# A change to a kernel

A Trainium2 kernel in raw Bass for eight cores. Each change is traced through the code before it is run; then its result is given, and at the end why.

## The inputs

From the reference program:

~~~python
kernel_name = 'mk_cond_resid_d1_seqx_r2_372cbf'
_drawn_inputs = setup_inputs
def setup_inputs(seed: int=0):
    np.random.seed(seed)
    _w = jnp.asarray
    def _rec_inputs():
        import jax
        import jax.numpy as jnp
        _rk = jax.random.key(seed)
        x = -0.0003929 + 0.9999 * jax.random.normal(jax.random.fold_in(_rk, 1), (128, 128, 512), jnp.float32)
        _lenS = 128 - jax.random.randint(jax.random.fold_in(_rk, 7), (128,), 0, max(1, 128 // 4) + 1, jnp.int32)
        _lenS2 = 128 - jax.random.randint(jax.random.fold_in(_rk, 8), (128,), 0, max(1, 128 // 4) + 1, jnp.int32)
        cond_1024 = 0.00782532 + 1.00527 * jax.random.normal(jax.random.fold_in(_rk, 11), (128, 512), jnp.float32)
        return (x, cond_1024)
    x, cond_1024 = _rec_inputs()
    def _L0_cond_setup():
        import jax, jax.numpy as jnp
        import numpy as np
        EPS = 1e-08
        key = jax.random.key(seed)
        ks = jax.random.split(key, 8)
        B, S, D, H = (8, 1024, 512, 512)
        scale = 1.0 / np.sqrt(D)
        return {'input_seq': jax.random.normal(ks[0], (B, S, D), dtype=jnp.float32), 'initial_hidden': jax.random.normal(ks[1], (B, H), dtype=jnp.float32), 'W_f': jax.random.normal(ks[2], (H, D), dtype=jnp.float32) * scale, 'b_f': jnp.zeros((H,), dtype=jnp.float32), 'W_i': jax.random.normal(ks[3], (H, D), dtype=jnp.float32) * scale, 'b_i': jnp.zeros((H,), dtype=jnp.float32), 'W_h': jax.random.normal(ks[4], (H, D), dtype=jnp.float32) * scale, 'b_h': jnp.zeros((H,), dtype=jnp.float32)}
    _L0_cond_all = _L0_cond_setup()
    _L0_cond_in = {k: v for k, v in _L0_cond_all.items() if k in ('W_f', 'b_f', 'W_i', 'b_i', 'W_h', 'b_h')}
    del _L0_cond_all
    return {'x': x, 'cond_1024': cond_1024, 'L0_cond_W_f': _L0_cond_in['W_f'], 'L0_cond_b_f': _L0_cond_in['b_f'], 'L0_cond_W_i': _L0_cond_in['W_i'], 'L0_cond_b_i': _L0_cond_in['b_i'], 'L0_cond_W_h': _L0_cond_in['W_h'], 'L0_cond_b_h': _L0_cond_in['b_h']}
def setup_inputs(seed=0):
    import zlib
    import numpy as np
    out = dict(_drawn_inputs(seed))
    spreads = {'L0_cond_b_f': (0.0, 2.0), 'L0_cond_b_i': (0.0, 2.0), 'L0_cond_b_h': (0.0, 2.0)}
    factors = {'L0_cond_W_f': 3.734, 'L0_cond_W_i': 3.713}
    for name, (base, spread) in spreads.items():
        noise = np.random.default_rng([zlib.crc32(name.encode()), seed]).standard_normal(out[name].shape)
        drawn = base * np.exp(spread * noise) if base else spread * noise
        out[name] = jnp.asarray(drawn.astype(out[name].dtype))
    for name, factor in factors.items():
        out[name] = (out[name] * factor).astype(out[name].dtype)
    return out
~~~

## The kernel

This version passes the check below.

~~~python
from contextlib import ExitStack
import numpy as np
import concourse.bass as bass
import concourse.mybir as mybir
from concourse.bass_utils import run_bass_kernel_spmd
P = 128
F32 = mybir.dt.float32
F32R = mybir.dt.float32r
BF16 = mybir.dt.bfloat16
ALU = mybir.AluOpType
ACT = mybir.ActivationFunctionType
CORES = 8
BATCH, TIME, DIM = 128, 128, 512
HIDDEN = 512
CORE_BATCH = BATCH // CORES
GB = 4
GROUPS = CORE_BATCH // GB
TOK = GB * TIME
KC = DIM // P
HC = HIDDEN // P
UNITS = GROUPS * HC
PAIRS = UNITS // 2
GROUP_PAIRS = HC // 2
W_CHUNKS = 3 * KC
PAD = TIME + 1
ROW = GB * PAD
BANKS = 8
X_SLOTS = 3
WEIGHT_SLOTS = 6
WARM_UPS = 12
EPS = 1e-8
FORGET, INPUT, CAND = range(3)
GATES = (FORGET, INPUT)
assert TIME == P and TOK == 512 and KC == HC == GB == 4 and DIM == HIDDEN
def build(nc, x, w_gates, w_cand, bias_in, cond_in, out):
    ctx = ExitStack()
    with ctx:
        def sb(name, shape, dt=F32):
            return ctx.enter_context(nc.sbuf_tensor(name, shape, dt))
        def sem(name):
            return ctx.enter_context(nc.semaphore(name))
        x_tile = sb("x_tile", [P, 2, KC, TOK])
        x_high = sb("x_high", [P, X_SLOTS, KC, TOK], F32R)
        x_low = sb("x_low", [P, X_SLOTS, KC, TOK], F32R)
        wg_high = sb("wg_high", [P, GROUP_PAIRS, KC, 4 * P], F32R)
        wg_low = sb("wg_low", [P, GROUP_PAIRS, KC, 4 * P], F32R)
        wc_high = sb("wc_high", [P, GROUP_PAIRS, KC, 2 * P], F32R)
        wc_low = sb("wc_low", [P, GROUP_PAIRS, KC, 2 * P], F32R)
        forget = sb("forget", [P, 2, 2, TOK])
        total = sb("total", [P, 2, 2, TOK])
        weight = sb("weight", [P, WEIGHT_SLOTS, 2, TOK])
        retain = sb("retain", [P, 2, 2, ROW])
        left = sb("left", [P, 2, ROW])
        decay = sb("decay", [P, 2, 2, ROW])
        info = sb("info", [P, 2, 2, ROW])
        start_at = sb("start_at", [P, 2, ROW])
        ones_at = sb("ones_at", [P, 2, ROW])
        keep = sb("keep", [P, 2, ROW])
        eps = sb("eps", [P, 1])
        cond = sb("cond", [P, HC, CORE_BATCH])
        bias = sb("bias", [P, 3, HC])
        logit_bank = [
            ctx.enter_context(nc.psum_tensor(f"logits{n}", [P, TOK], F32)) for n in range(BANKS)
        ]
        first_x_loaded = [sem(f"first_x_loaded{c}") for c in range(KC)]
        x_loaded = [None] + [sem(f"x_loaded{g}") for g in range(1, GROUPS)]
        w_loaded = [sem(f"w_loaded{n}") for n in range(W_CHUNKS)]
        bias_loaded = sem("bias_loaded")
        cond_loaded = sem("cond_loaded")
        out_begun = [sem(f"out_begun{g}") for g in range(GROUPS)]
        base_added = [sem(f"base_added{k}") for k in range(PAIRS)]
        info_added = [sem(f"info_added{k}") for k in range(PAIRS)]
        last_added = sem("last_added")
        consts_ready = sem("consts_ready")
        start_ready = sem("start_ready")
        x_high_ready = sem("x_high_ready")
        x_low_ready = sem("x_low_ready")
        w_high_ready = sem("w_high_ready")
        w_low_ready = sem("w_low_ready")
        logits_ready = sem("logits_ready")
        gates_ready = sem("gates_ready")
        gate_sum_ready = sem("gate_sum_ready")
        log_sum_ready = sem("log_sum_ready")
        recip_ready = sem("recip_ready")
        forget_normed = sem("forget_normed")
        input_normed = sem("input_normed")
        retain_ready = sem("retain_ready")
        decay_ready = sem("decay_ready")
        left_ready = sem("left_ready")
        weight_ready = sem("weight_ready")
        cand_gated = sem("cand_gated")
        info_summed = sem("info_summed")
        last = PAIRS - 1
        order = []
        EARLY_AT, EARLY = 4, (0, 1)
        for k in range(PAIRS):
            order += [(u, kind) for u in (2 * k, 2 * k + 1) for kind in GATES]
            if k == EARLY_AT:
                order += [(u, CAND) for j in EARLY for u in (2 * j, 2 * j + 1)]
        order += [(u, CAND) for j in range(PAIRS) if j not in EARLY for u in (2 * j, 2 * j + 1)]
        place = {tile: n for n, tile in enumerate(order)}
        def bank_of(u, kind):
            return logit_bank[place[u, kind] % BANKS]
        def group_of(u):
            return divmod(u, HC)
        def flat(t):
            return t.rearrange("p j s -> p (j s)")
        def padded(t):
            return flat(t).rearrange("p (b s) -> p b s", s=PAD)[:, :, 1:PAD]
        def plain(t):
            return flat(t).rearrange("p (b s) -> p b s", s=TIME)
        def pads(t):
            return flat(t).rearrange("p (b s) -> p b s", s=PAD)[:, :, 0:1]
        def cand_part(t, n):
            q, c = divmod(2 * n, KC)
            return t[:, q, c : c + 2, :].rearrange("p c n -> p (c n)")
        raw = [t[:, s, j, :] for t in (forget, total, weight) for s in range(2) for j in range(2)]
        W_TILES = [
            (wg_high[:, n // KC, n % KC, :], wg_low[:, n // KC, n % KC, :], raw[n]) for n in range(2 * KC)
        ] + [(cand_part(wc_high, n), cand_part(wc_low, n), raw[2 * KC + n]) for n in range(KC)]
        def w_source(n):
            return w_gates[n // KC, n % KC] if n < 2 * KC else w_cand[n - 2 * KC]
        def x_split(g):
            return KC + g
        block = ctx.enter_context(nc.Block())
        @block.sync
        def _(sp):
            for c in range(KC):
                sp.dma_start(x_tile[:, 0, c, :], x[0, :, c, :]).then_inc(first_x_loaded[c], 16)
            for n in range(KC, W_CHUNKS):
                sp.dma_start(W_TILES[n][2], w_source(n)).then_inc(w_loaded[n], 16)
                if n == KC:
                    sp.dma_start(bias[:, :, :], bias_in).then_inc(bias_loaded, 16)
            sp.dma_start(cond[:, :, :], cond_in).then_inc(cond_loaded, 16)
            sp.dma_start(x_tile[:, 1, :, :], x[1]).then_inc(x_loaded[1], 16)
            def begin_out(g):
                to = out[g].rearrange("p h (b s) -> p (h b) s", s=PAD)[:, :, 1:PAD]
                of = x[g].rearrange("p h (b s) -> p (h b) s", s=TIME)
                sp.dma_start(to, of).then_inc(out_begun[g], 16)
            begin_out(0)
            for g in range(2, GROUPS):
                sp.wait_ge(x_high_ready, x_split(g - 2))
                sp.wait_ge(x_low_ready, x_split(g - 2))
                sp.dma_start(x_tile[:, g % 2, :, :], x[g]).then_inc(x_loaded[g], 16)
                begin_out(g - 1)
            begin_out(GROUPS - 1)
            for k in range(PAIRS):
                sp.wait_ge(base_added[k], 16)
            for k in range(PAIRS - 1):
                sp.wait_ge(info_added[k], 16)
            sp.wait_ge(info_added[last], 16)
            sp.wait_ge(last_added, 16)
        @block.gpsimd
        def _(pool):
            def pad_start(k):
                g, q = divmod(k, GROUP_PAIRS)
                if k == 0:
                    pool.wait_ge(cond_loaded, 16)
                    pool.wait_ge(consts_ready, 5)
                else:
                    pool.wait_ge(decay_ready, k)
                nc.gpsimd.tensor_copy(
                    start_at[:, :, :].rearrange("p j (b s) -> p j b s", s=PAD)[:, :, :, 0],
                    cond[:, 2 * q : 2 * q + 2, g * GB : (g + 1) * GB],
                ).then_inc(start_ready, 1)
            def add_base(k):
                g, q = divmod(k, GROUP_PAIRS)
                pool.wait_ge(decay_ready, k + 1)
                pool.wait_ge(out_begun[g], 16)
                pool.dma_start(
                    out[g, :, 2 * q : 2 * q + 2, :], decay[:, k % 2, :, :], accum_op=ALU.add
                ).then_inc(base_added[k], 16)
            def add_info(k):
                g, q = divmod(k, GROUP_PAIRS)
                pool.wait_ge(info_summed, k + 1)
                pool.wait_ge(base_added[k], 16)
                pool.dma_start(
                    out[g, :, 2 * q : 2 * q + 2, :], info[:, k % 2, :, :], accum_op=ALU.add
                ).then_inc(info_added[k], 16)
            def add_last(j):
                g, q = divmod(last, GROUP_PAIRS)
                pool.wait_ge(info_summed, last + j + 1)
                pool.wait_ge(base_added[last], 16)
                pool.dma_start(
                    out[g, :, 2 * q + j, :], info[:, last % 2, j, :], accum_op=ALU.add
                ).then_inc((info_added[last], last_added)[j], 16)
            nc.gpsimd.memset(eps[:, :], EPS).then_inc(consts_ready, 1)
            nc.gpsimd.memset(keep[:, :, :], 1.0).then_inc(consts_ready, 1)
            nc.gpsimd.memset(ones_at[:, :, :], 0.0).then_inc(consts_ready, 1)
            nc.gpsimd.memset(start_at[:, :, :], 0.0).then_inc(consts_ready, 1)
            nc.gpsimd.memset(
                retain[:, :, :, :].rearrange("p k j (b s) -> p (k j b) s", s=PAD)[:, :, 0:1], 0.0
            ).then_inc(consts_ready, 1)
            nc.gpsimd.memset(
                info[:, :, :, :].rearrange("p k j (b s) -> p (k j b) s", s=PAD)[:, :, 0:1], 0.0
            ).then_inc(consts_ready, 1)
            pool.wait_ge(consts_ready, 3)
            nc.gpsimd.memset(pads(keep[:, :, :]), 0.0).then_inc(consts_ready, 1)
            nc.gpsimd.memset(pads(ones_at[:, :, :]), 1.0).then_inc(consts_ready, 1)
            for k in range(PAIRS):
                pad_start(k)
                add_base(k)
                if k == EARLY_AT:
                    for j in EARLY:
                        add_info(j)
            for k in range(len(EARLY), last):
                add_info(k)
            for j in range(2):
                add_last(j)
        @block.scalar
        def _(act):
            def split_high(c):
                act.wait_ge(first_x_loaded[c], 16)
                nc.scalar.copy(x_high[:, 0, c, :], x_tile[:, 0, c, :]).then_inc(x_high_ready, 1)
            def split_group(g):
                act.wait_ge(x_loaded[g], 16)
                if g >= X_SLOTS:
                    act.wait_ge(logits_ready, place[(g - X_SLOTS) * HC + HC - 1, CAND] + 1)
                nc.scalar.copy(
                    x_high[:, g % X_SLOTS, :, :].rearrange("p c t -> p (c t)"),
                    x_tile[:, g % 2, :, :].rearrange("p c t -> p (c t)"),
                ).then_inc(x_high_ready, 1)
            def weights_high(n):
                high, _, rows = W_TILES[n]
                act.wait_ge(w_loaded[n], 16)
                nc.scalar.copy(high, rows).then_inc(w_high_ready, 1)
            def gates(k, j):
                u = 2 * k + j
                h = u % HC
                for kind in GATES:
                    act.wait_ge(logits_ready, place[u, kind] + 1)
                    to = forget[:, k % 2, j, :] if kind == FORGET else weight[:, k % WEIGHT_SLOTS, j, :]
                    nc.scalar.activation(
                        to, bank_of(u, kind)[:, :], ACT.Sigmoid, bias=bias[:, kind, h : h + 1]
                    ).then_inc(gates_ready, 1)
            def recip(k):
                t = flat(total[:, k % 2, :, :])
                act.wait_ge(gate_sum_ready, k + 1)
                nc.scalar.activation(t, t, ACT.Ln, bias=eps[:, 0:1]).then_inc(log_sum_ready, 1)
                act.wait_ge(log_sum_ready, k + 1)
                nc.scalar.activation(t, t, ACT.Exp, scale=-1.0).then_inc(recip_ready, 1)
            def retained(k):
                act.wait_ge(forget_normed, k + 1)
                if k >= 2:
                    act.wait_ge(decay_ready, k - 1)
                    act.wait_ge(left_ready, k - 1)
                nc.scalar.activation(
                    padded(retain[:, k % 2, :, :]), plain(forget[:, k % 2, :, :]), ACT.Identity, bias=eps[:, 0:1]
                ).then_inc(retain_ready, 1)
            def load_sigmoid():
                nc.scalar.preload_act_table_set("sigmoid_and_others")
            def load_log():
                nc.scalar.preload_act_table_set("natural_log_exp_and_others")
            for n in range(KC):
                act.dma_start(W_TILES[n][2], w_source(n)).then_inc(w_loaded[n], 16)
            load_sigmoid()
            for c in range(KC):
                split_high(c)
                weights_high(c)
            for n in range(KC, W_CHUNKS):
                weights_high(n)
            act.wait_ge(bias_loaded, 16)
            act.wait_ge(consts_ready, 8)
            act.wait_ge(w_low_ready, W_CHUNKS)
            gates(0, 0)
            gates(0, 1)
            load_log()
            split_group(1)
            recip(0)
            for k in range(PAIRS - 1):
                load_sigmoid()
                if k + 1 >= WEIGHT_SLOTS:
                    act.wait_ge(cand_gated, 2 * (k + 1 - WEIGHT_SLOTS) + 2)
                gates(k + 1, 0)
                retained(k)
                gates(k + 1, 1)
                load_log()
                if k in (1, 3):
                    split_group((k + 3) // 2)
                recip(k + 1)
            retained(last)
        @block.vector
        def _(dve):
            def first_low(c):
                dve.wait_ge(x_high_ready, c + 1)
                nc.vector.tensor_tensor(
                    x_low[:, 0, c, :], x_tile[:, 0, c, :], x_high.bitcast(F32)[:, 0, c, :], ALU.subtract
                ).then_inc(x_low_ready, 1)
            def group_low(g):
                dve.wait_ge(x_high_ready, x_split(g))
                nc.vector.tensor_tensor(
                    x_low[:, g % X_SLOTS, :, :].rearrange("p c t -> p (c t)"),
                    x_tile[:, g % 2, :, :].rearrange("p c t -> p (c t)"),
                    x_high.bitcast(F32)[:, g % X_SLOTS, :, :].rearrange("p c t -> p (c t)"),
                    ALU.subtract,
                ).then_inc(x_low_ready, 1)
            def weights_low(n):
                high, low, rows = W_TILES[n]
                dve.wait_ge(w_high_ready, n + 1)
                nc.vector.tensor_tensor(low, rows, high.bitcast(F32), ALU.subtract).then_inc(w_low_ready, 1)
            def sum_gates(k):
                dve.wait_ge(gates_ready, 4 * k + 4)
                if k >= 2:
                    dve.wait_ge(input_normed, k - 1)
                nc.vector.tensor_tensor(
                    flat(total[:, k % 2, :, :]),
                    flat(forget[:, k % 2, :, :]),
                    flat(weight[:, k % WEIGHT_SLOTS, :, :]),
                    ALU.add,
                ).then_inc(gate_sum_ready, 1)
            def norm_forget(k):
                dve.wait_ge(recip_ready, k + 1)
                t = flat(forget[:, k % 2, :, :])
                nc.vector.tensor_tensor(t, t, flat(total[:, k % 2, :, :]), ALU.mult).then_inc(forget_normed, 1)
            def norm_input(k):
                dve.wait_ge(recip_ready, k + 1)
                t = flat(weight[:, k % WEIGHT_SLOTS, :, :])
                nc.vector.tensor_tensor(t, t, flat(total[:, k % 2, :, :]), ALU.mult).then_inc(input_normed, 1)
            def decay_base(k):
                dve.wait_ge(retain_ready, k + 1)
                dve.wait_ge(start_ready, k + 1)
                if k >= 2:
                    dve.wait_ge(base_added[k - 2], 16)
                nc.vector.tensor_tensor_scan(
                    flat(decay[:, k % 2, :, :]), flat(retain[:, k % 2, :, :]), flat(start_at[:, :, :]),
                    0.0, ALU.mult, ALU.add,
                ).then_inc(decay_ready, 1)
            def decay_left(k):
                dve.wait_ge(retain_ready, k + 1)
                if k >= 1:
                    dve.wait_ge(weight_ready, k)
                nc.vector.tensor_tensor_scan(
                    flat(left[:, :, :])[:, ::-1], flat(retain[:, k % 2, :, :])[:, ::-1], flat(ones_at[:, :, :])[:, ::-1],
                    1.0, ALU.mult, ALU.add,
                ).then_inc(left_ready, 1)
            def weigh(k):
                dve.wait_ge(left_ready, k + 1)
                dve.wait_ge(input_normed, k + 1)
                t = plain(weight[:, k % WEIGHT_SLOTS, :, :])
                nc.vector.tensor_tensor(t, t, padded(left[:, :, :]), ALU.mult).then_inc(weight_ready, 1)
            def gate_candidate(k, j):
                u = 2 * k + j
                dve.wait_ge(weight_ready, k + 1)
                dve.wait_ge(logits_ready, place[u, CAND] + 1)
                if k >= 2:
                    dve.wait_ge(info_added[k - 2], 16)
                nc.vector.scalar_tensor_tensor(
                    info[:, k % 2, j, :].rearrange("p (b s) -> p b s", s=PAD)[:, :, 1:PAD],
                    bank_of(u, CAND)[:, :].rearrange("p (b s) -> p b s", s=TIME),
                    bias[:, CAND, u % HC : u % HC + 1],
                    weight[:, k % WEIGHT_SLOTS, j, :].rearrange("p (b s) -> p b s", s=TIME),
                    ALU.add, ALU.mult,
                ).then_inc(cand_gated, 1)
            def sum_info(k):
                dve.wait_ge(cand_gated, 2 * k + 2)
                t = flat(info[:, k % 2, :, :])
                nc.vector.tensor_tensor_scan(
                    t, flat(keep[:, :, :]), t, 0.0, ALU.mult, ALU.add
                ).then_inc(info_summed, 1)
            def sum_last(j):
                dve.wait_ge(cand_gated, 2 * last + j + 1)
                t = info[:, last % 2, j, :]
                nc.vector.tensor_tensor_scan(
                    t, keep[:, j, :], t, 0.0, ALU.mult, ALU.add
                ).then_inc(info_summed, 1)
            def result(k):
                gate_candidate(k, 0)
                gate_candidate(k, 1)
                sum_info(k)
            for c in range(KC):
                first_low(c)
                weights_low(c)
            for n in range(KC, W_CHUNKS):
                weights_low(n)
            dve.wait_ge(consts_ready, 8)
            dve.wait_ge(bias_loaded, 16)
            sum_gates(0)
            for k in range(PAIRS - 1):
                norm_forget(k)
                norm_input(k)
                if k == 0:
                    group_low(1)
                if k == EARLY_AT:
                    for j in EARLY:
                        result(j)
                decay_base(k)
                sum_gates(k + 1)
                if k in (1, 3):
                    group_low((k + 3) // 2)
                decay_left(k)
                weigh(k)
            norm_forget(last)
            norm_input(last)
            result(2)
            decay_base(last)
            result(3)
            decay_left(last)
            weigh(last)
            for k in range(4, last):
                result(k)
            for j in range(2):
                gate_candidate(last, j)
                sum_last(j)
        @block.tensor
        def _(pe):
            def bank_freed(n):
                if n < BANKS:
                    return
                u, kind = order[n - BANKS]
                if kind == CAND:
                    pe.wait_ge(cand_gated, u + 1)
                else:
                    pe.wait_ge(gates_ready, 2 * u + kind + 1)
            def weights_of(u, kind, c):
                q, j = divmod(u % HC, 2)
                if kind == CAND:
                    cols = slice(j * P, (j + 1) * P)
                    return wc_high[:, q, c, cols], wc_low[:, q, c, cols]
                cols = slice((2 * j + kind) * P, (2 * j + kind + 1) * P)
                return wg_high[:, q, c, cols], wg_low[:, q, c, cols]
            def warm_up():
                ones = nc.const_aps.tensor(1.0, [P, TOK], BF16)
                for _ in range(WARM_UPS):
                    nc.tensor.matmul(logit_bank[BANKS - 1][:, :], ones[:, 0:P], ones, start=True, stop=True)
            def first_gates():
                tiles = order[:4]
                for c in range(KC):
                    pe.wait_ge(x_high_ready, c + 1)
                    pe.wait_ge(w_high_ready, c + 1)
                    for u, kind in tiles:
                        high, _ = weights_of(u, kind, c)
                        nc.tensor.matmul(
                            bank_of(u, kind)[:, :], high, x_high[:, 0, c, :], start=c == 0, stop=False
                        )
                    pe.wait_ge(x_low_ready, c + 1)
                    for u, kind in tiles:
                        high, _ = weights_of(u, kind, c)
                        nc.tensor.matmul(
                            bank_of(u, kind)[:, :], high, x_low[:, 0, c, :], start=False, stop=False
                        )
                    pe.wait_ge(w_low_ready, c + 1)
                    for u, kind in tiles:
                        _, low = weights_of(u, kind, c)
                        done = nc.tensor.matmul(
                            bank_of(u, kind)[:, :], low, x_high[:, 0, c, :], start=False, stop=c == KC - 1
                        )
                        if c == KC - 1:
                            done.then_inc(logits_ready, 1)
            def project(u, kind):
                s = u // HC % X_SLOTS
                bank = bank_of(u, kind)
                for c in range(KC):
                    high, low = weights_of(u, kind, c)
                    xh, xl = x_high[:, s, c, :], x_low[:, s, c, :]
                    nc.tensor.matmul(bank[:, :], high, xh, start=c == 0, stop=False)
                    nc.tensor.matmul(bank[:, :], high, xl, start=False, stop=False)
                    done = nc.tensor.matmul(bank[:, :], low, xh, start=False, stop=c == KC - 1)
                done.then_inc(logits_ready, 1)
            warm_up()
            first_gates()
            for n in range(4, len(order)):
                u, kind = order[n]
                bank_freed(n)
                if u == 2 and kind == FORGET:
                    pe.wait_ge(w_low_ready, 2 * KC)
                if u == 0 and kind == CAND:
                    pe.wait_ge(w_low_ready, W_CHUNKS)
                if u >= HC and u % HC == 0 and kind == FORGET:
                    pe.wait_ge(x_low_ready, x_split(u // HC))
                project(u, kind)
def program():
    nc = bass.Bass("TRN2", target_bir_lowering=False)
    def dram(name, shape, kind="ExternalInput"):
        return nc.dram_tensor(name + "_dram", shape, F32, kind=kind).ap()
    build(
        nc,
        dram("x", (GROUPS, P, KC, TOK)),
        dram("w_gates", (GROUP_PAIRS, KC, P, 4 * P)),
        dram("w_cand", (KC, P, 4 * P)),
        dram("bias", (P, 3, HC)),
        dram("cond", (P, HC, CORE_BATCH)),
        dram("out", (GROUPS, P, HC, ROW), "ExternalOutput"),
    )
    return nc
def kernel(x, cond_1024, L0_cond_W_f, L0_cond_b_f, L0_cond_W_i, L0_cond_b_i, L0_cond_W_h, L0_cond_b_h):
    nc = program()
    xs = np.asarray(x).reshape(CORES, GROUPS, GB, TIME, KC, P).transpose(0, 1, 5, 4, 2, 3)
    xs = np.ascontiguousarray(xs).reshape(CORES, GROUPS, P, KC, TOK)
    gates = np.stack([np.asarray(L0_cond_W_f), np.asarray(L0_cond_W_i)])
    gates = gates.reshape(2, GROUP_PAIRS, 2, P, KC, P).transpose(1, 4, 5, 2, 0, 3)
    gates = np.ascontiguousarray(gates).reshape(GROUP_PAIRS, KC, P, 4 * P)
    cand = np.asarray(L0_cond_W_h).reshape(GROUP_PAIRS, 2 * P, 2, 2, P).transpose(0, 2, 4, 3, 1)
    cand = np.ascontiguousarray(cand).reshape(KC, P, 4 * P)
    bias = np.stack([np.asarray(L0_cond_b_f), np.asarray(L0_cond_b_i), np.asarray(L0_cond_b_h)])
    bias = np.ascontiguousarray(bias.reshape(3, HC, P).transpose(2, 0, 1))
    conds = np.asarray(cond_1024).reshape(CORES, CORE_BATCH, HC, P).transpose(0, 3, 2, 1)
    conds = np.ascontiguousarray(conds)
    in_maps = [
        {
            "x_dram": xs[k], "w_gates_dram": gates, "w_cand_dram": cand,
            "bias_dram": bias, "cond_dram": conds[k],
        } for k in range(CORES)
    ]
    r = run_bass_kernel_spmd(nc, in_maps, core_ids=list(range(CORES)))
    outs = np.stack([r.results[k]["out_dram"] for k in range(CORES)])
    outs = outs.reshape(CORES, GROUPS, P, HC, GB, PAD)[..., 1:].transpose(0, 1, 4, 5, 3, 2)
    return np.ascontiguousarray(outs).reshape(BATCH, TIME, DIM)
~~~

## The check

Each version is built for the chip and then run in the instruction-level simulator with its race detector on. The run must end, and the outputs must be finite and agree with the reference within bounds. A version can fail by a data race, a semaphore race, a deadlock, NaN or inf, wrong values, a read of memory that it has not written, or a refusal by the build. The simulator fills memory that was never written with NaN and refuses most reads of bytes that still belong to an earlier tile. The race detector takes semaphore waits and drains, with what follows from them, as order. Queue order serves between TensorE's matmuls and transposes, except in the row-tile case below; on another engine it does not order a compute instruction's write after an earlier compute instruction's read, whatever the distance. It also counts as data races, when nothing orders them, two engines on one PSUM bank and 32-partition quadrant, reads included; two matmuls from different row tiles of one tiling mode into one bank and quadrant; and two Pool instructions in which different Q7 cores both read or both write the same 16 partitions, the cores being counted from each operand's start partition. A wait on an engine's compute instruction covers its earlier compute instructions. Most reads of SBUF or PSUM bytes last written under another tensor's name are refused, padding included.

## Change 1, to the kernel above

~~~diff
--- before.py
+++ after.py
@@ -25,9 +25,8 @@
 PAD = TIME + 1
 ROW = GB * PAD
 BANKS = 8
-X_SLOTS = 3
-WEIGHT_SLOTS = 6
-WARM_UPS = 12
+RAW_SLOT = 2
+WARM_UPS = 24
 EPS = 1e-8
 FORGET, INPUT, CAND = range(3)
 GATES = (FORGET, INPUT)
@@ -39,20 +38,18 @@
             return ctx.enter_context(nc.sbuf_tensor(name, shape, dt))
         def sem(name):
             return ctx.enter_context(nc.semaphore(name))
-        x_tile = sb("x_tile", [P, 2, KC, TOK])
-        x_high = sb("x_high", [P, X_SLOTS, KC, TOK], F32R)
-        x_low = sb("x_low", [P, X_SLOTS, KC, TOK], F32R)
+        x_tile = sb("x_tile", [P, KC, ROW])
+        x_high = sb("x_high", [P, GROUPS, KC, TOK], F32R)
+        x_low = sb("x_low", [P, GROUPS, KC, TOK], F32R)
         wg_high = sb("wg_high", [P, GROUP_PAIRS, KC, 4 * P], F32R)
         wg_low = sb("wg_low", [P, GROUP_PAIRS, KC, 4 * P], F32R)
         wc_high = sb("wc_high", [P, GROUP_PAIRS, KC, 2 * P], F32R)
         wc_low = sb("wc_low", [P, GROUP_PAIRS, KC, 2 * P], F32R)
         forget = sb("forget", [P, 2, 2, TOK])
-        total = sb("total", [P, 2, 2, TOK])
-        weight = sb("weight", [P, WEIGHT_SLOTS, 2, TOK])
+        total = sb("total", [P, 2, 2, ROW])
+        weight = sb("weight", [P, PAIRS, 2, TOK])
         retain = sb("retain", [P, 2, 2, ROW])
-        left = sb("left", [P, 2, ROW])
-        decay = sb("decay", [P, 2, 2, ROW])
-        info = sb("info", [P, 2, 2, ROW])
+        state = sb("state", [P, 4, 2, ROW])
         start_at = sb("start_at", [P, 2, ROW])
         ones_at = sb("ones_at", [P, 2, ROW])
         keep = sb("keep", [P, 2, ROW])
@@ -68,9 +65,9 @@
         bias_loaded = sem("bias_loaded")
         cond_loaded = sem("cond_loaded")
         out_begun = [sem(f"out_begun{g}") for g in range(GROUPS)]
-        base_added = [sem(f"base_added{k}") for k in range(PAIRS)]
-        info_added = [sem(f"info_added{k}") for k in range(PAIRS)]
-        last_added = sem("last_added")
+        base_added = [sem(f"base_added{k}") for k in range(PAIRS - 1)]
+        info_added = [sem(f"info_added{k}") for k in range(PAIRS - 1)]
+        last_stored = [sem(f"last_stored{j}") for j in range(2)]
         consts_ready = sem("consts_ready")
         start_ready = sem("start_ready")
         x_high_ready = sem("x_high_ready")
@@ -90,14 +87,11 @@
         weight_ready = sem("weight_ready")
         cand_gated = sem("cand_gated")
         info_summed = sem("info_summed")
+        last_base_ready = sem("last_base_ready")
+        last_ready = sem("last_ready")
         last = PAIRS - 1
-        order = []
-        EARLY_AT, EARLY = 4, (0, 1)
-        for k in range(PAIRS):
-            order += [(u, kind) for u in (2 * k, 2 * k + 1) for kind in GATES]
-            if k == EARLY_AT:
-                order += [(u, CAND) for j in EARLY for u in (2 * j, 2 * j + 1)]
-        order += [(u, CAND) for j in range(PAIRS) if j not in EARLY for u in (2 * j, 2 * j + 1)]
+        last_g, last_q = divmod(last, GROUP_PAIRS)
+        order = [(u, kind) for u in range(UNITS) for kind in GATES] + [(u, CAND) for u in range(UNITS)]
         place = {tile: n for n, tile in enumerate(order)}
         def bank_of(u, kind):
             return logit_bank[place[u, kind] % BANKS]
@@ -105,16 +99,26 @@
             return divmod(u, HC)
         def flat(t):
             return t.rearrange("p j s -> p (j s)")
+        def behind_pads(t):
+            return t.rearrange("p (b s) -> p b s", s=PAD)[:, :, 1:PAD]
         def padded(t):
-            return flat(t).rearrange("p (b s) -> p b s", s=PAD)[:, :, 1:PAD]
+            return behind_pads(flat(t))
+        def steps(t):
+            return t.rearrange("p (b s) -> p b s", s=TIME)
         def plain(t):
-            return flat(t).rearrange("p (b s) -> p b s", s=TIME)
+            return steps(flat(t))
         def pads(t):
             return flat(t).rearrange("p (b s) -> p b s", s=PAD)[:, :, 0:1]
+        def sums(k):
+            return flat(total[:, k % 2, :, :])[:, 0 : 2 * TOK]
+        def info_slot(k):
+            return (2, 3, 0)[k % 3]
+        def info_of(k):
+            return state[:, info_slot(k), :, :]
         def cand_part(t, n):
             q, c = divmod(2 * n, KC)
             return t[:, q, c : c + 2, :].rearrange("p c n -> p (c n)")
-        raw = [t[:, s, j, :] for t in (forget, total, weight) for s in range(2) for j in range(2)]
+        raw = [weight[:, s, j, :] for s in range(RAW_SLOT, PAIRS) for j in range(2)]
         W_TILES = [
             (wg_high[:, n // KC, n % KC, :], wg_low[:, n // KC, n % KC, :], raw[n]) for n in range(2 * KC)
         ] + [(cand_part(wc_high, n), cand_part(wc_low, n), raw[2 * KC + n]) for n in range(KC)]
@@ -125,38 +129,42 @@
         block = ctx.enter_context(nc.Block())
         @block.sync
         def _(sp):
+            def load_w(n):
+                sp.dma_start(W_TILES[n][2], w_source(n)).then_inc(w_loaded[n], 16)
+            def begin_out(g):
+                chunks = 2 * last_q if g == last_g else HC
+                sp.dma_start(out[g, :, 0:chunks, :], x[g, :, 0:chunks, :]).then_inc(out_begun[g], 16)
             for c in range(KC):
-                sp.dma_start(x_tile[:, 0, c, :], x[0, :, c, :]).then_inc(first_x_loaded[c], 16)
-            for n in range(KC, W_CHUNKS):
-                sp.dma_start(W_TILES[n][2], w_source(n)).then_inc(w_loaded[n], 16)
-                if n == KC:
-                    sp.dma_start(bias[:, :, :], bias_in).then_inc(bias_loaded, 16)
+                sp.dma_start(x_tile[:, c, :], x[0, :, c, :]).then_inc(first_x_loaded[c], 16)
+                load_w(c)
+            load_w(KC)
+            sp.dma_start(bias[:, :, :], bias_in).then_inc(bias_loaded, 16)
+            for n in range(KC + 1, W_CHUNKS):
+                load_w(n)
             sp.dma_start(cond[:, :, :], cond_in).then_inc(cond_loaded, 16)
-            sp.dma_start(x_tile[:, 1, :, :], x[1]).then_inc(x_loaded[1], 16)
-            def begin_out(g):
-                to = out[g].rearrange("p h (b s) -> p (h b) s", s=PAD)[:, :, 1:PAD]
-                of = x[g].rearrange("p h (b s) -> p (h b) s", s=TIME)
-                sp.dma_start(to, of).then_inc(out_begun[g], 16)
-            begin_out(0)
-            for g in range(2, GROUPS):
-                sp.wait_ge(x_high_ready, x_split(g - 2))
-                sp.wait_ge(x_low_ready, x_split(g - 2))
-                sp.dma_start(x_tile[:, g % 2, :, :], x[g]).then_inc(x_loaded[g], 16)
+            for g in range(1, GROUPS):
+                sp.wait_ge(x_high_ready, x_split(g - 1))
+                sp.wait_ge(x_low_ready, x_split(g - 1))
+                sp.dma_start(x_tile[:, :, :], x[g]).then_inc(x_loaded[g], 16)
                 begin_out(g - 1)
-            begin_out(GROUPS - 1)
-            for k in range(PAIRS):
+            begin_out(last_g)
+            for j in range(2):
+                sp.wait_ge(last_ready, j + 1)
+                sp.dma_start(
+                    out[last_g, :, 2 * last_q + j, :], state[:, info_slot(last), j, :]
+                ).then_inc(last_stored[j], 16)
+            for k in range(last):
                 sp.wait_ge(base_added[k], 16)
-            for k in range(PAIRS - 1):
                 sp.wait_ge(info_added[k], 16)
-            sp.wait_ge(info_added[last], 16)
-            sp.wait_ge(last_added, 16)
+            for j in range(2):
+                sp.wait_ge(last_stored[j], 16)
         @block.gpsimd
         def _(pool):
             def pad_start(k):
                 g, q = divmod(k, GROUP_PAIRS)
                 if k == 0:
                     pool.wait_ge(cond_loaded, 16)
-                    pool.wait_ge(consts_ready, 5)
+                    pool.wait_ge(consts_ready, 6)
                 else:
                     pool.wait_ge(decay_ready, k)
                 nc.gpsimd.tensor_copy(
@@ -168,22 +176,15 @@
                 pool.wait_ge(decay_ready, k + 1)
                 pool.wait_ge(out_begun[g], 16)
                 pool.dma_start(
-                    out[g, :, 2 * q : 2 * q + 2, :], decay[:, k % 2, :, :], accum_op=ALU.add
+                    out[g, :, 2 * q : 2 * q + 2, :], state[:, k % 2, :, :], accum_op=ALU.add
                 ).then_inc(base_added[k], 16)
             def add_info(k):
                 g, q = divmod(k, GROUP_PAIRS)
                 pool.wait_ge(info_summed, k + 1)
                 pool.wait_ge(base_added[k], 16)
                 pool.dma_start(
-                    out[g, :, 2 * q : 2 * q + 2, :], info[:, k % 2, :, :], accum_op=ALU.add
+                    out[g, :, 2 * q : 2 * q + 2, :], info_of(k), accum_op=ALU.add
                 ).then_inc(info_added[k], 16)
-            def add_last(j):
-                g, q = divmod(last, GROUP_PAIRS)
-                pool.wait_ge(info_summed, last + j + 1)
-                pool.wait_ge(base_added[last], 16)
-                pool.dma_start(
-                    out[g, :, 2 * q + j, :], info[:, last % 2, j, :], accum_op=ALU.add
-                ).then_inc((info_added[last], last_added)[j], 16)
             nc.gpsimd.memset(eps[:, :], EPS).then_inc(consts_ready, 1)
             nc.gpsimd.memset(keep[:, :, :], 1.0).then_inc(consts_ready, 1)
             nc.gpsimd.memset(ones_at[:, :, :], 0.0).then_inc(consts_ready, 1)
@@ -192,33 +193,26 @@
                 retain[:, :, :, :].rearrange("p k j (b s) -> p (k j b) s", s=PAD)[:, :, 0:1], 0.0
             ).then_inc(consts_ready, 1)
             nc.gpsimd.memset(
-                info[:, :, :, :].rearrange("p k j (b s) -> p (k j b) s", s=PAD)[:, :, 0:1], 0.0
+                state[:, 2:4, :, :].rearrange("p k j (b s) -> p (k j b) s", s=PAD)[:, :, 0:1], 0.0
             ).then_inc(consts_ready, 1)
             pool.wait_ge(consts_ready, 3)
             nc.gpsimd.memset(pads(keep[:, :, :]), 0.0).then_inc(consts_ready, 1)
             nc.gpsimd.memset(pads(ones_at[:, :, :]), 1.0).then_inc(consts_ready, 1)
             for k in range(PAIRS):
                 pad_start(k)
-                add_base(k)
-                if k == EARLY_AT:
-                    for j in EARLY:
-                        add_info(j)
-            for k in range(len(EARLY), last):
+                if k < last:
+                    add_base(k)
+            for k in range(last):
                 add_info(k)
-            for j in range(2):
-                add_last(j)
         @block.scalar
         def _(act):
             def split_high(c):
                 act.wait_ge(first_x_loaded[c], 16)
-                nc.scalar.copy(x_high[:, 0, c, :], x_tile[:, 0, c, :]).then_inc(x_high_ready, 1)
+                nc.scalar.copy(steps(x_high[:, 0, c, :]), behind_pads(x_tile[:, c, :])).then_inc(x_high_ready, 1)
             def split_group(g):
                 act.wait_ge(x_loaded[g], 16)
-                if g >= X_SLOTS:
-                    act.wait_ge(logits_ready, place[(g - X_SLOTS) * HC + HC - 1, CAND] + 1)
                 nc.scalar.copy(
-                    x_high[:, g % X_SLOTS, :, :].rearrange("p c t -> p (c t)"),
-                    x_tile[:, g % 2, :, :].rearrange("p c t -> p (c t)"),
+                    plain(x_high[:, g, :, :]), padded(x_tile[:, :, :])
                 ).then_inc(x_high_ready, 1)
             def weights_high(n):
                 high, _, rows = W_TILES[n]
@@ -229,12 +223,12 @@
                 h = u % HC
                 for kind in GATES:
                     act.wait_ge(logits_ready, place[u, kind] + 1)
-                    to = forget[:, k % 2, j, :] if kind == FORGET else weight[:, k % WEIGHT_SLOTS, j, :]
+                    to = forget[:, k % 2, j, :] if kind == FORGET else weight[:, k, j, :]
                     nc.scalar.activation(
                         to, bank_of(u, kind)[:, :], ACT.Sigmoid, bias=bias[:, kind, h : h + 1]
                     ).then_inc(gates_ready, 1)
             def recip(k):
-                t = flat(total[:, k % 2, :, :])
+                t = sums(k)
                 act.wait_ge(gate_sum_ready, k + 1)
                 nc.scalar.activation(t, t, ACT.Ln, bias=eps[:, 0:1]).then_inc(log_sum_ready, 1)
                 act.wait_ge(log_sum_ready, k + 1)
@@ -261,7 +255,6 @@
                 weights_high(n)
             act.wait_ge(bias_loaded, 16)
             act.wait_ge(consts_ready, 8)
-            act.wait_ge(w_low_ready, W_CHUNKS)
             gates(0, 0)
             gates(0, 1)
             load_log()
@@ -269,8 +262,8 @@
             recip(0)
             for k in range(PAIRS - 1):
                 load_sigmoid()
-                if k + 1 >= WEIGHT_SLOTS:
-                    act.wait_ge(cand_gated, 2 * (k + 1 - WEIGHT_SLOTS) + 2)
+                if k + 1 == RAW_SLOT:
+                    act.wait_ge(w_low_ready, W_CHUNKS)
                 gates(k + 1, 0)
                 retained(k)
                 gates(k + 1, 1)
@@ -284,15 +277,14 @@
             def first_low(c):
                 dve.wait_ge(x_high_ready, c + 1)
                 nc.vector.tensor_tensor(
-                    x_low[:, 0, c, :], x_tile[:, 0, c, :], x_high.bitcast(F32)[:, 0, c, :], ALU.subtract
+                    steps(x_low[:, 0, c, :]), behind_pads(x_tile[:, c, :]),
+                    steps(x_high.bitcast(F32)[:, 0, c, :]), ALU.subtract,
                 ).then_inc(x_low_ready, 1)
             def group_low(g):
                 dve.wait_ge(x_high_ready, x_split(g))
                 nc.vector.tensor_tensor(
-                    x_low[:, g % X_SLOTS, :, :].rearrange("p c t -> p (c t)"),
-                    x_tile[:, g % 2, :, :].rearrange("p c t -> p (c t)"),
-                    x_high.bitcast(F32)[:, g % X_SLOTS, :, :].rearrange("p c t -> p (c t)"),
-                    ALU.subtract,
+                    plain(x_low[:, g, :, :]), padded(x_tile[:, :, :]),
+                    plain(x_high.bitcast(F32)[:, g, :, :]), ALU.subtract,
                 ).then_inc(x_low_ready, 1)
             def weights_low(n):
                 high, low, rows = W_TILES[n]
@@ -301,68 +293,80 @@
             def sum_gates(k):
                 dve.wait_ge(gates_ready, 4 * k + 4)
                 if k >= 2:
-                    dve.wait_ge(input_normed, k - 1)
+                    dve.wait_ge(weight_ready, k - 1)
                 nc.vector.tensor_tensor(
-                    flat(total[:, k % 2, :, :]),
+                    sums(k),
                     flat(forget[:, k % 2, :, :]),
-                    flat(weight[:, k % WEIGHT_SLOTS, :, :]),
+                    flat(weight[:, k, :, :]),
                     ALU.add,
                 ).then_inc(gate_sum_ready, 1)
             def norm_forget(k):
                 dve.wait_ge(recip_ready, k + 1)
                 t = flat(forget[:, k % 2, :, :])
-                nc.vector.tensor_tensor(t, t, flat(total[:, k % 2, :, :]), ALU.mult).then_inc(forget_normed, 1)
+                nc.vector.tensor_tensor(t, t, sums(k), ALU.mult).then_inc(forget_normed, 1)
             def norm_input(k):
                 dve.wait_ge(recip_ready, k + 1)
-                t = flat(weight[:, k % WEIGHT_SLOTS, :, :])
-                nc.vector.tensor_tensor(t, t, flat(total[:, k % 2, :, :]), ALU.mult).then_inc(input_normed, 1)
+                t = flat(weight[:, k, :, :])
+                nc.vector.tensor_tensor(t, t, sums(k), ALU.mult).then_inc(input_normed, 1)
             def decay_base(k):
                 dve.wait_ge(retain_ready, k + 1)
                 dve.wait_ge(start_ready, k + 1)
                 if k >= 2:
                     dve.wait_ge(base_added[k - 2], 16)
                 nc.vector.tensor_tensor_scan(
-                    flat(decay[:, k % 2, :, :]), flat(retain[:, k % 2, :, :]), flat(start_at[:, :, :]),
+                    flat(state[:, k % 2, :, :]), flat(retain[:, k % 2, :, :]), flat(start_at[:, :, :]),
                     0.0, ALU.mult, ALU.add,
                 ).then_inc(decay_ready, 1)
             def decay_left(k):
                 dve.wait_ge(retain_ready, k + 1)
-                if k >= 1:
-                    dve.wait_ge(weight_ready, k)
+                dve.wait_ge(forget_normed, k + 1)
+                dve.wait_ge(input_normed, k + 1)
                 nc.vector.tensor_tensor_scan(
-                    flat(left[:, :, :])[:, ::-1], flat(retain[:, k % 2, :, :])[:, ::-1], flat(ones_at[:, :, :])[:, ::-1],
+                    flat(total[:, k % 2, :, :])[:, ::-1],
+                    flat(retain[:, k % 2, :, :])[:, ::-1],
+                    flat(ones_at[:, :, :])[:, ::-1],
                     1.0, ALU.mult, ALU.add,
                 ).then_inc(left_ready, 1)
             def weigh(k):
                 dve.wait_ge(left_ready, k + 1)
-                dve.wait_ge(input_normed, k + 1)
-                t = plain(weight[:, k % WEIGHT_SLOTS, :, :])
-                nc.vector.tensor_tensor(t, t, padded(left[:, :, :]), ALU.mult).then_inc(weight_ready, 1)
+                t = plain(weight[:, k, :, :])
+                nc.vector.tensor_tensor(t, t, padded(total[:, k % 2, :, :]), ALU.mult).then_inc(weight_ready, 1)
+            def last_base():
+                t = flat(state[:, last % 2, :, :])
+                dve.wait_ge(decay_ready, last + 1)
+                dve.wait_ge(x_loaded[last_g], 16)
+                nc.vector.tensor_tensor(
+                    t, t, flat(x_tile[:, 2 * last_q : 2 * last_q + 2, :]), ALU.add
+                ).then_inc(last_base_ready, 1)
             def gate_candidate(k, j):
                 u = 2 * k + j
                 dve.wait_ge(weight_ready, k + 1)
                 dve.wait_ge(logits_ready, place[u, CAND] + 1)
-                if k >= 2:
-                    dve.wait_ge(info_added[k - 2], 16)
+                if k >= 3:
+                    dve.wait_ge(info_added[k - 3], 16)
+                elif k == 2:
+                    dve.wait_ge(base_added[last - 1], 16)
                 nc.vector.scalar_tensor_tensor(
-                    info[:, k % 2, j, :].rearrange("p (b s) -> p b s", s=PAD)[:, :, 1:PAD],
-                    bank_of(u, CAND)[:, :].rearrange("p (b s) -> p b s", s=TIME),
-                    bias[:, CAND, u % HC : u % HC + 1],
-                    weight[:, k % WEIGHT_SLOTS, j, :].rearrange("p (b s) -> p b s", s=TIME),
-                    ALU.add, ALU.mult,
+                    behind_pads(info_of(k)[:, j, :]), steps(bank_of(u, CAND)[:, :]),
+                    bias[:, CAND, u % HC : u % HC + 1], steps(weight[:, k, j, :]), ALU.add, ALU.mult,
                 ).then_inc(cand_gated, 1)
             def sum_info(k):
                 dve.wait_ge(cand_gated, 2 * k + 2)
-                t = flat(info[:, k % 2, :, :])
+                t = flat(info_of(k))
                 nc.vector.tensor_tensor_scan(
                     t, flat(keep[:, :, :]), t, 0.0, ALU.mult, ALU.add
                 ).then_inc(info_summed, 1)
             def sum_last(j):
                 dve.wait_ge(cand_gated, 2 * last + j + 1)
-                t = info[:, last % 2, j, :]
+                t = info_of(last)[:, j, :]
                 nc.vector.tensor_tensor_scan(
                     t, keep[:, j, :], t, 0.0, ALU.mult, ALU.add
                 ).then_inc(info_summed, 1)
+            def finish_last(j):
+                dve.wait_ge(info_summed, last + j + 1)
+                dve.wait_ge(last_base_ready, 1)
+                t = info_of(last)[:, j, :]
+                nc.vector.tensor_tensor(t, t, state[:, last % 2, j, :], ALU.add).then_inc(last_ready, 1)
             def result(k):
                 gate_candidate(k, 0)
                 gate_candidate(k, 1)
@@ -380,9 +384,6 @@
                 norm_input(k)
                 if k == 0:
                     group_low(1)
-                if k == EARLY_AT:
-                    for j in EARLY:
-                        result(j)
                 decay_base(k)
                 sum_gates(k + 1)
                 if k in (1, 3):
@@ -391,16 +392,18 @@
                 weigh(k)
             norm_forget(last)
             norm_input(last)
-            result(2)
+            result(0)
             decay_base(last)
-            result(3)
+            result(1)
             decay_left(last)
             weigh(last)
-            for k in range(4, last):
+            last_base()
+            for k in range(2, last):
                 result(k)
             for j in range(2):
                 gate_candidate(last, j)
                 sum_last(j)
+                finish_last(j)
         @block.tensor
         def _(pe):
             def bank_freed(n):
@@ -447,11 +450,11 @@
                         if c == KC - 1:
                             done.then_inc(logits_ready, 1)
             def project(u, kind):
-                s = u // HC % X_SLOTS
+                g = u // HC
                 bank = bank_of(u, kind)
                 for c in range(KC):
                     high, low = weights_of(u, kind, c)
-                    xh, xl = x_high[:, s, c, :], x_low[:, s, c, :]
+                    xh, xl = x_high[:, g, c, :], x_low[:, g, c, :]
                     nc.tensor.matmul(bank[:, :], high, xh, start=c == 0, stop=False)
                     nc.tensor.matmul(bank[:, :], high, xl, start=False, stop=False)
                     done = nc.tensor.matmul(bank[:, :], low, xh, start=False, stop=c == KC - 1)
@@ -474,7 +477,7 @@
         return nc.dram_tensor(name + "_dram", shape, F32, kind=kind).ap()
     build(
         nc,
-        dram("x", (GROUPS, P, KC, TOK)),
+        dram("x", (GROUPS, P, KC, ROW)),
         dram("w_gates", (GROUP_PAIRS, KC, P, 4 * P)),
         dram("w_cand", (KC, P, 4 * P)),
         dram("bias", (P, 3, HC)),
@@ -485,7 +488,7 @@
 def kernel(x, cond_1024, L0_cond_W_f, L0_cond_b_f, L0_cond_W_i, L0_cond_b_i, L0_cond_W_h, L0_cond_b_h):
     nc = program()
     xs = np.asarray(x).reshape(CORES, GROUPS, GB, TIME, KC, P).transpose(0, 1, 5, 4, 2, 3)
-    xs = np.ascontiguousarray(xs).reshape(CORES, GROUPS, P, KC, TOK)
+    xs = np.pad(xs, [(0, 0)] * 5 + [(1, 0)]).reshape(CORES, GROUPS, P, KC, ROW)
     gates = np.stack([np.asarray(L0_cond_W_f), np.asarray(L0_cond_W_i)])
     gates = gates.reshape(2, GROUP_PAIRS, 2, P, KC, P).transpose(1, 4, 5, 2, 0, 3)
     gates = np.ascontiguousarray(gates).reshape(GROUP_PAIRS, KC, P, 4 * P)
~~~

### Trace

1. The diff in order.
- Constants: `X_SLOTS` and `WEIGHT_SLOTS` go, `RAW_SLOT = 2` comes, and there are 24 warm-ups.
- Buffers: `x_tile` has one slot of padded rows, `x_high` and `x_low` have four, `weight` has eight, and `total` has padded rows. `state` (4 slots) replaces `decay`, `info` and `left`.
- Semaphores: `base_added` and `info_added` shrink to 7. `last_stored`, `last_base_ready` and `last_ready` are new.
- Order: all gates come first, then all CAND tiles. Helpers are added, and `raw` lies in `weight` slots 2..7.
- SP: `load_w(c)` is interleaved with the x chunks, loads run in one slot, `begin_out` is a straight copy, and the last pair is stored directly.
- Pool: `consts_ready` 6, pad memset of `state[:, 2:4]`, `add_last` removed.
- ACT: padded reads, slots by group or pair, and the `w_low_ready` wait moves to k+1 == 2.
- DVE: `left` goes into `total`; `last_base` and `finish_last` are new; results run after the loop.
- PE: slot by group. Host: x is padded.

2. Space. x_tile 8256, x_high and x_low 65536, weights 49152, forget 8192, total 8256, weight 32768, retain 8256, state 16512. The three row constants take 12384, and eps, cond and bias about 352. The sum is 209664 bytes against about 212,800, so about 3,100 remain. It fits.

3. Who loads the raw weights? SP now runs `for c in range(KC)`: the x chunk, then `load_w(c)`, which is `sp.dma_start(W_TILES[n][2], w_source(n)).then_inc(w_loaded[n], 16)` for n = 0..3. Then come n = 4 and 5..11. In the old code n = 0..3 were loaded by ACT: `for n in range(KC): act.dma_start(W_TILES[n][2], w_source(n)).then_inc(w_loaded[n], 16)`. Is that loop removed?

4. Counting lines decides it. The hunk `-229,12 +223,12` ends at old line 240, the wait on `log_sum_ready`. The next hunk, `-261,7 +255,6`, opens at the second `weights_high(n)`. Both have an offset of -6, so old lines 241..260 are unchanged. They hold the Exp activation, `retained`, the two table loaders, the ACT DMA loop (254-255), `load_sigmoid()` and the split loop. The ACT loop stays.

5. So raw[0] = `weight[:, 2, 0, :]` is written by an ACT DMA and by an SP DMA, and likewise raw[1..3]. Does anything order them? ACT issues its four at the start with no wait. SP issues its own between x chunks with no wait. The Trainium skill's DMA page says that even the same queue does not order two DMAs, and only a completion wait does. None lies between, so this is a write-write race on every schedule.

6. What follows from it: `w_loaded[0]` reaches 32 while `weights_high(0)` waits for 16. Increments of either DMA can meet the wait, so the other may still write while ACT's copy and DVE's `weights_low` read. The bytes are equal, but the accesses are unordered. The wait is also ambiguous, which is a semaphore race on top. The DMA's data write comes before its increment.

7. x_tile with one slot. The load of x[1] waits for 4 and 4, x[2] for 5 and 5, x[3] for 6 and 6. `split_group` and `group_low` raise those counts after reading. `last_base` reads chunks 2..3 of x[3] behind `x_loaded[last_g]`, and no later load exists. Closed.

8. Progress. `split_group(2)` on ACT at k = 1 needs `x_loaded[2]`, hence `group_low(1)` at DVE k = 0. u = 8 needs x_low 6 from DVE k = 1, and u = 12 needs 7 from k = 3. CAND of u = 0 at n = 32 needs `gates_ready` 25, which depends on no result. n = 40 needs `cand_gated` 1 from `result(0)`. `out_begun[2]` follows the x_split(2) wait, met at k = 1. No cycle is seen.

9. `total`. `decay_left(k)` overwrites the sums only after `forget_normed` and `input_normed` reach k+1. `sum_gates(k)` waits for `weight_ready` k-1, so `weigh(k-2)` has read it. Fine.

10. `weight` slots 2..7 as gates. `gates(2, 0)` waits for `w_low_ready` 12, after the raw reads by both engines. Slots 0 and 1 hold no raw data.

11. `state` slots. Decay uses k % 2; info uses 2, 3, 0, 2, 3, 0, 2, 3. k = 2 takes slot 0 behind `base_added[6]`, k = 3 waits for `info_added[0]`, and k = 7 for `info_added[4]`. Slot 1 keeps decay 7 for `finish_last`. The order holds.

12. The pads of slot 0? The memset zeroes only `state[:, 2:4]` pads. `decay_base(6)` writes the whole row of slot 0, and at a pad it gives 0 * previous + start_at = cond. `gate_candidate(2, j)` writes only behind the pads. `sum_info(2)` then scans with keep = 0 at the pad: 0 * previous + cond = cond, carried through the 128 steps. Output of pair 2 gains pair 6's cond, of size about 1, and pair 5 in slot 0 gains it again. These values are wrong beyond any plausible bound. No line clears those pads.

13. The last pair. `info_summed` reaches 8 and 9, matching `last + j + 1`; the store waits for `last_ready` j+1, and the chunks are 2 and 3. `begin_out(3)` copies chunks 0..1 only, so nothing overlaps. `np.pad` puts the zero in front, matching `[:, :, 1:PAD]`.

14. Two faults are certain. The doubled load of raw[0..3] is met at the kernel's start, and its overlapping unordered writes precede the ambiguous semaphore counts. The stale pads of slot 0 show only when outputs are compared. The forecast is a data race on the raw weight tiles, with a semaphore race on `w_loaded` as the nearest alternative.

Verdict before the run: it fails with a data race (chance of passing: 3 in 100).

### Result

The version failed with a data race.

~~~text
RaceCondition: Single-core race (core 0)
WRITE(weight) without proper synchronization with prior op WRITE(weight) that updates w_loaded0 to 16, but this WRITE only waited on w_loaded0 >= 0. Both are SDMA packets (numbered per (queue, engine) ring, over the whole run, in the order their producers registered them): prior is packets on HWDGE queue of Activation (qActDynamicHW) engines 0,1,2,3,4,5,6,7,8,9,10,11,12,13,14,15 (#0 on engine 0); current is packets on HWDGE queue of SP (qSPDynamicHW) engines 0,1,2,3,4,5,6,7,8,9,10,11,12,13,14,15 (#1 on engine 0): different DMA queues, and nothing but a waited semaphore orders packets across qu [cut]
Prior Instruction I-169 : ACT DMACopy out=[dt.float32@weight_set+2048:[[8192, 128], [1, 512]]] in=[dt.float32@w_gates_dram_set:[[512, 128], [1, 512]]] queue=qActDynamicHW mode=Copy oob_is_err=True cce_op=AluOpType.bypass single_packet=False ant_dge_precooked=True  update:S[w_loaded0]+=16
Current Instruction I-47 :  SP DMACopy out=[dt.float32@weight_set+2048:[[8192, 128], [1, 512]]] in=[dt.float32@w_gates_dram_set:[[512, 128], [1, 512]]] queue=qSPDynamicHW mode=Copy oob_is_err=True cce_op=AluOpType.bypass single_packet=False ant_dge_precooked=True  update:S[w_loaded0]+=16
~~~

## Trying a fix

Step 5 found this race: I-169 on ACT and I-47 on SP, at `weight_set+2048`, both write raw[0], and the later one waits only for `w_loaded0 >= 0`. One loader must remain. SP's interleaved load is the change's intent, so ACT's loop goes. Step 12's stale pads of slot 0 also need clearing.

~~~diff
--- before.py
+++ after.py
@@ -90,4 +90,5 @@
         last_base_ready = sem("last_base_ready")
         last_ready = sem("last_ready")
+        pads_cleared = sem("pads_cleared")
         last = PAIRS - 1
         last_g, last_q = divmod(last, GROUP_PAIRS)
@@ -203,4 +204,6 @@
                 if k < last:
                     add_base(k)
+            pool.wait_ge(base_added[last - 1], 16)
+            nc.gpsimd.memset(pads(state[:, 0, :, :]), 0.0).then_inc(pads_cleared, 1)
             for k in range(last):
                 add_info(k)
@@ -246,6 +249,4 @@
             def load_log():
                 nc.scalar.preload_act_table_set("natural_log_exp_and_others")
-            for n in range(KC):
-                act.dma_start(W_TILES[n][2], w_source(n)).then_inc(w_loaded[n], 16)
             load_sigmoid()
             for c in range(KC):
@@ -347,4 +348,5 @@
                 elif k == 2:
                     dve.wait_ge(base_added[last - 1], 16)
+                    dve.wait_ge(pads_cleared, 1)
                 nc.vector.scalar_tensor_tensor(
                     behind_pads(info_of(k)[:, j, :]), steps(bank_of(u, CAND)[:, :]),
~~~

Each raw tile now has one writer and each `w_loaded` ends at 16. The pad memset follows the DMA that reads decay 6 and precedes `gate_candidate(2, j)`, so pairs 2 and 5 start their sums from zero. Pool waits only for a DMA it has already issued, and no SBUF is added. The remaining risk is another fault in the reused slots that the early race hid; the counts retraced show none. Chance of passing: 85 in 100.

The patched version passed the check.

The run confirms that one loader per raw tile, together with the pad clearing, passes; neither cure was run alone, and the patched version was not run on a chip. Both faults are cured at their source. ACT gives up issuing the first four weight loads. In `gate_candidate` for k = 2, the kept wait on `base_added[last - 1]` is redundant: `pads_cleared` already follows Pool's wait on it.

## Why change 1 failed

Only a waited semaphore orders the writes of two DMAs on the ACT and SP queues to the same bytes, as the message says; the Trainium skill's DMA page tells the author to wait on the first DMA's completion semaphore. Before the change SP loaded weights from n = KC on, so each tile had one loader.

A chip could be harmed (not run). The bytes are equal, but by that page early engine completions of both DMAs can fill the count: eight engines of each could make the 16 that `weights_high(n)` awaits while part of the tile is unwritten.

The trace in hindsight. Steps 3 to 5 decided it, and they hold: the message shows the two loads from two queues.

Step 1 is partly false where it says that `state` replaces `decay`, `info` and `left`: `state` replaces the first two, and `left` goes into `total`, as its DVE line says.

Step 7 is partly false: "`split_group` and `group_low` raise those counts". The first 4 of each come from `split_high` and `first_low`; the other two supply 5 to 7. Its conclusion stands.

Step 12's fault did not show in the failing version's run, which stopped earlier, but the code bears it out: nothing there clears cond from slot 0's pads before `sum_info(2)` scans them. The patched version clears them on Pool after `base_added[last - 1]`, and `gate_candidate` for k = 2 waits for `pads_cleared`. No run showed wrong values from it.

To carry over. When a change moves a DMA load to another engine's queue, check that the old issuing loop is gone, and that every increment of a load semaphore beyond the value its reader waits for is ordered after that wait or after the increments that the wait counts.
